# A change to a kernel

A Trainium2 kernel in raw Bass. Each change is traced through the code before it is run; then its result is given, and at the end why.

## The inputs

From the reference program:

~~~python
kernel_name = 'mk_decoder_postln_d2_seqx_r8_ce7ea5'
~~~

The reference program's inputs, by name, type and shape:

~~~text
x: float32 [4, 256, 256]
ctx_512: float32 [4, 256, 64]
L0_attn_Wqkv: float32 [768, 256]
L0_attn_bqkv: float32 [768]
L0_attn_Wout: float32 [256, 256]
L0_attn_bout: float32 [256]
L0_xattn_W_k: float32 [64, 64]
L0_xattn_b_k: float32 [64]
L0_xattn_ln_gamma: float32 [256]
L0_xattn_ln_beta: float32 [256]
L0_ffn_W_g: float32 [1024, 256]
L0_ffn_W_u: float32 [1024, 256]
L0_ffn_W_d: float32 [256, 1024]
L1_attn_wq: float32 [256, 2048]
L1_attn_bq: float32 [2048]
L1_attn_wkv: float32 [256, 1024]
L1_attn_bkv: float32 [1024]
L1_attn_wo: float32 [2048, 256]
L1_xattn_Wq: float32 [256, 256]
L1_xattn_Wkv_expand: float32 [512, 64]
L1_xattn_Wout: float32 [256, 256]
L1_ffn_gate_w: float32 [16, 256]
L1_ffn_expert_bias: float32 [16]
L1_ffn_w_gate: float32 [16, 128, 256]
L1_ffn_w_up: float32 [16, 128, 256]
L1_ffn_w_down: float32 [16, 256, 128]
L1_ffn_sw_gate: float32 [128, 256]
L1_ffn_sw_up: float32 [128, 256]
L1_ffn_sw_down: float32 [256, 128]
~~~

## The kernel

This version passes the check below. Parts that the changes do not touch are left out, as marked.

~~~python
from contextlib import ExitStack
import numpy as np
import concourse.bass as bass
from concourse import mybir
F32 = mybir.dt.float32
BF16 = mybir.dt.bfloat16
U32 = mybir.dt.uint32
ACT = mybir.ActivationFunctionType
ALU = mybir.AluOpType
AX = mybir.AxisListType
P = 128
B, S, D = 4, 256, 256
TILES = B * S // P
C = D // P
NH, HD = 16, 16
G, QPG, DW = 4, 4, 128
L = 64
FF = 1024
E, I, TOPK = 16, 128, 4
EPS_LN, EPS_X, EPS_F = 1e-5, 1e-6, 1e-8
NEG = -1e30
ROUND = 1.5 * 2.0 ** 23
AHEAD = 4
START = 1
UN = 12
UW = 12
N_P, N_PT = 4, 3
class Steps:
    def __init__(self, sem):
        self.sem = sem
    def done(self, u):
        return u + (1 + AHEAD)
    def free(self, u, ring):
        return u + (1 + AHEAD - ring)
class BankUses:
    def __init__(self):
        self.count = [START, START, START]
        self.turn = 0
        self.of = {}
    def take(self, key):
        n = self.turn
        self.of[key] = (n, self.count[n])
        self.count[n] += 1
        self.turn = (n + 1) % 3
        return self.of[key]
def build(nc, t, stop=6):
    ctx = ExitStack()
    with ctx:
        def sb(name, shape, dt=F32):
            return ctx.enter_context(nc.sbuf_tensor(name, shape, dt))
        def sem(name):
            return ctx.enter_context(nc.semaphore(name))
        X = sb("X", [P, TILES, D])
        XT = sb("XT", [P, C, B * S])
# ... lines 55 to 105 left out
        sg = sb("sg", [P, 2, 512])
        pr = sb("pr", [P, 2, 512])
        prT = sb("prT", [P, 4, 512])
        ww = sb("ww", [P, 2560])
        bw = sb("bw", [P, 8])
        bws = sb("bws", [P, 8])
        bvw = sb("bvw", [P, P])
        pes = sb("pes", [P, 2, S])
        peb = sb("peb", [P, 5, S])
        qw = sb("qw", [P, QPG, B * S])
        kw = sb("kw", [P, B * S])
        vw = sb("vw", [P, TILES, DW])
        aw = sb("aw", [P, 2, QPG, S])
        xq = sb("xq", [P, C, D])
        xkv = sb("xkv", [L, 2 * D])
        xo = sb("xo", [P, C, D])
        gw = sb("gw", [P, C, E])
        eb = sb("eb", [P, E])
        we = wqkv[:, :, :]
# ... lines 125 to 132 left out
        cws = sb("cws", [P, TILES, E])
        csum = sb("csum", [P, TILES])
        cinv = sb("cinv", [P, TILES])
        cw = sb("cw", [P, TILES, E])
        cwe = sb("cwe", [P, 2, TILES])
        raw = qw[:, :, :].rearrange("p (u c) n -> p u c n", u=2)
        hid = aw[:, :, :, :].rearrange("p a h n -> p (a h n)").rearrange("p (s n) -> p s n", s=4)
        def bank(name):
            return ctx.enter_context(nc.psum_tensor(name, [P, 512], F32))
        pS = [bank("pS0"), bank("pS1")]
        pT = bank("pT")
        pO = [bank("pO0"), bank("pO1")]
        pG = [bank("pG0"), bank("pG1"), bank("pG2")]
        ld = {k: sem("loaded_" + k) for k in ("x0", "x", "qkv", "a0", "x1", "ctx", "f", "w", "x2", "e",
                                              "wide", "wo", "exp0", "exp1")}
        consts = sem("consts")
        zeroed = sem("zeroed")
        gfull = [sem(f"general{n}_full") for n in range(3)]
        gread = [sem(f"general{n}_read") for n in range(3)]
        k_spread = [[sem(f"keys{j}{tl}_spread") for tl in range(C)] for j in range(2)]
        passed = {e: sem("passed_" + e) for e in ("dve", "pe", "sp")}
        score = Steps(sem("score_done"))
        maxed = Steps(sem("max_done"))
        exped = Steps(sem("exp_done"))
        recip = Steps(sem("recip_done"))
        normed = Steps(sem("norm_done"))
        transp = Steps(sem("transpose_done"))
        copied = Steps(sem("probT_done"))
# ... lines 161 to 173 left out
        e_step = sem("e_step")
        e_gu = Steps(sem("e_gate_up"))
        e_silu = Steps(sem("e_silu"))
        e_h = Steps(sem("e_hidden"))
        e_cw = sem("e_cw")
        stored = sem("stored")
        uses = BankUses()
        LOOP_USES = {3: (0, 16, G), 5: (2, 8, E // 2)}
        base = {}
        def loop_uses(sub, extra=0):
            first, per, count = LOOP_USES[sub]
            base[sub] = list(uses.count)
            for n in range(2):
                uses.count[n] += (first + per * count + extra) // 2
        def gk(sub, i, n):
            first, per, _ = LOOP_USES[sub]
            return i * (per // 2) + (base[sub][n % 2] + (first + n) // 2)
        def g_take(pe, k, n):
            pe.wait_ge(gread[n], k)
            return pG[n]
        def g_wait(eng, k, n):
            eng.wait_ge(gfull[n], k + 1)
            return pG[n]
        def g_result(eng, k, n):
            eng.wait_ge(gread[n], k + 1)
        def full(eng, *key):
            n, k = uses.of[key]
            return g_wait(eng, k, n), n
        def result(eng, *key):
            n, k = uses.of[key]
            g_result(eng, k, n)
        KINDS = (("first", 0), ("second", 0), ("second", 2))
        narrow_units = [(4 * hg + o, kind) for hg in range(4) for kind, o in KINDS]
        wide_units = [(o, kind) for b in range(B) for kind, o in KINDS]
        UNITS_AT = {0: 0, 3: B * UN, 4: B * UN + G * UW}
        OUTS_AT = {0: 0, 3: B * 2, 4: B * 2 + G * 8}
        def by_head(ap, kind):
            return ap.rearrange("p (h k) -> p h k", h=4 if kind == "first" else 2)
        FIRST_STEP = -13
        STEPS_END = {0: (B - 1) * UN + 53, 4: (B - 1) * UN + 22}
        LAST_AT = {0: 50, 4: 20}
        LAST_AT = {0: 50, 4: 20}
        LAST_AT = {0: 50, 4: 20}
        SPREADS = {0: 0, 4: B // 2}
        def tasks(sub, s):
            return [(b, s - UN * b) for b in range(B)]
        def unit(sub, s):
            if 0 <= s < B * UN:
                return s // UN, s % UN, UNITS_AT[sub] + s
            return None
        def f_unit(o, at):
            return (o - at) // 2 if 0 <= o - at < 8 and (o - at) % 2 == 0 else None
        LN_STEPS = [4, 3, 3, 3, 3, 3]
        block = ctx.enter_context(nc.Block())
        @block.tensor
        def _(pe):
# ... lines 230 to 233 left out
            def take(*key):
                n, k = uses.take(key)
                return g_take(pe, k, n), n
            def score_unit(sub, u0, u, b, h0, kind):
                pe.wait_ge(exped.sem, exped.free(u0 + u, 2))
                bank = pS[u % 2]
                v = by_head(bank[:, :], kind)
# ... lines 241 to 255 left out
            def transpose_unit(u0, u):
                pe.wait_ge(normed.sem, normed.done(u0 + u))
                pe.wait_ge(copied.sem, copied.free(u0 + u, 1))
                for q in range(4):
                    a = pe.transpose(pT[:, q * P:(q + 1) * P], prob[:, u % N_P, q * P:(q + 1) * P], ident[:, :])
                a.then_inc(transp.sem, 1)
# ... lines 262 to 278 left out
            def transpose_batch(src, *key):
                bank, n = take(*key)
                for c in range(C):
                    for q in range(2):
                        a = pe.transpose(bank[:, c * S + q * P:c * S + (q + 1) * P], src[:, q, c * P:(c + 1) * P], ident[:, :])
                a.then_inc(gfull[n], 1)
# ... lines 285 to 298 left out
            def project_values(sub, b):
                bank, n = take("v", sub, b)
                for q in range(2):
                    tok = b * S + q * P
                    if sub == 4:
                        a = pe.matmul(bank[:, q * D:(q + 1) * D], cx[:, tok:tok + P], xkv[:, D:2 * D], start=True, stop=True)
                    else:
                        for c in range(C):
                            a = pe.matmul(bank[:, q * D:(q + 1) * D], XT[:, c, tok:tok + P], wqkv[:, c, 2 * D:3 * D],
                                          start=c == 0, stop=c == 1)
                a.then_inc(gfull[n], 1)
            def out_projection(sub, b, wo):
                if sub == 0 and b == 0:
                    pe.wait_ge(ld["a0"], 64)
                pe.wait_ge(oread.sem, oread.done(OUTS_AT[sub] + 2 * b + 1))
                bank, n = take("out", sub, b)
                for q in range(2):
                    for c in range(C):
                        a = pe.matmul(bank[:, q * D:(q + 1) * D], an[:, b % 2, c, q * P:(q + 1) * P], wo[:, c, :],
                                      start=c == 0, stop=c == 1)
                a.then_inc(gfull[n], 1)
# ... lines 320 to 380 left out
            def stream(sub, wo):
                for s in range(FIRST_STEP, STEPS_END[sub]):
                    at = unit(sub, s)
                    if at is not None:
                        b, k, _ = at
                        if k == 0:
                            result(pe, "q", sub, b)
                            result(pe, "v", sub, b)
                        if k in (0, 6):
                            pe.wait_ge(k_spread[b % 2][k // 6], 8 * 16 * (SPREADS[sub] + b // 2 + 1))
                        score_unit(sub, UNITS_AT[sub], s, b, *narrow_units[k])
                    if unit(sub, s - 3) is not None:
                        transpose_unit(UNITS_AT[sub], s - 3)
                    at = unit(sub, s - 4)
                    if at is not None:
                        b, k, _ = at
                        value_unit(sub, UNITS_AT[sub], 2 * b + k // 6, OUTS_AT[sub], s - 4, k % 6 == 0, b, *narrow_units[k])
                    for b, o in tasks(sub, s):
                        if o == -11:
                            if sub == 0:
                                pe.wait_ge(ld["x" if b else "x0"], 16)
                            else:
                                pe.wait_ge(x_done[3], b + 1)
                            transpose_batch(X[:, 2 * b:2 * b + 2, :], "xT", sub, b)
                        if o == -10:
                            project(sub, b, "q")
                        if o == -9:
                            project(sub, b, "k")
                        if o == -8:
                            project_values(sub, b)
                        if o == 17:
                            out_projection(sub, b, wo)
                        if sub == 0 and stop > 1:
                            gated_softmax(b, o)
                        if sub == 0 and stop > 2:
                            feed_forward(b, o)
                        if o == LAST_AT[sub] and stop > (3 if sub == 0 else 5):
                            pe.wait_ge(x_done[2 if sub == 0 else 4], b + 1)
                            transpose_batch(X[:, 2 * b:2 * b + 2, :], "last", sub, b)
# ... lines 420 to 443 left out
            if stop > 3:
# ... lines 445 to 447 left out
                with pe.Fori(0, G) as g:
                    pe.wait_ge(ld["wide"], (g + 1) * 48)
                    for h in range(QPG + 1):
                        for half in range(2):
                            n = 2 * h + half
                            bank = g_take(pe, gk(3, g, n), n % 2)
                            for c in range(C):
                                w = ww[:, c * 512 + h * P:c * 512 + (h + 1) * P] if h < QPG else ww[:, 1024 + c * 256:1024 + c * 256 + P]
                                a = pe.matmul(bank[:, :], w, XT[:, c, half * 512:(half + 1) * 512], start=c == 0, stop=c == 1)
                            a.then_inc(gfull[n % 2], 1)
                    for half in range(2):
                        n = 10 + half
                        bank = g_take(pe, gk(3, g, n), n % 2)
                        for q in range(4):
                            for c in range(C):
                                a = pe.matmul(bank[:, q * P:(q + 1) * P], XT[:, c, (4 * half + q) * P:(4 * half + q + 1) * P],
                                              ww[:, 1024 + c * 256 + P:1024 + (c + 1) * 256], start=c == 0, stop=c == 1)
                        a.then_inc(gfull[n % 2], 1)
                    for n in (10, 11):
                        g_result(pe, gk(3, g, n), n % 2)
                    pe.wait_ge(ld["wo"], (g + 1) * 16)
                    wide_attention(g, ww[:, 1536:2560])
            if stop > 4:
                pe.wait_ge(ld["x2"], 48)
                stream(4, xo)
            if stop > 5:
                pe.wait_ge(ld["e"], 32)
                loop_uses(5, extra=4)
                for b in range(B):
                    result(pe, "last", 4, b)
                for n in (0, 1):
                    bank = g_take(pe, base[5][n], n)
                    for q in range(4):
                        for c in range(C):
                            tile = 4 * n + q
                            a = pe.matmul(bank[:, q * E:(q + 1) * E], XT[:, c, tile * P:(tile + 1) * P], gw[:, c, :],
                                          start=c == 0, stop=c == 1)
                    a.then_inc(gfull[n % 2], 1)
                def gate_up(v, q):
                    s, half = (q // 2) % 2, q % 2
                    pe.wait_ge(e_silu.sem, e_silu.free(v, 2))
                    pe.wait_ge(e_h.sem, e_h.free(v, 2))
                    for u, bank in ((0, pS[half]), (1, (pT, pG[2])[half])):
                        for c in range(C):
                            o = u * D + c * P
                            a = pe.matmul(bank[:, :], we[:, s, o:o + P], XT[:, c, half * 512:(half + 1) * 512], start=c == 0, stop=c == 1)
                    a.then_inc(e_gu.sem, 1)
                def down(i, v, q):
                    pe.wait_ge(e_h.sem, e_h.done(v))
                    for n in (2 * q, 2 * q + 1):
                        bank = g_take(pe, gk(5, i, n), n % 2)
                        for w in range(2):
                            o = (2 * (n % 2) + w) * P
                            a = pe.matmul(bank[:, w * D:(w + 1) * D], hid[:, q % 4, o:o + P], we[:, (q // 2) % 2, 2 * D:3 * D],
                                          start=True, stop=True)
                        a.then_inc(gfull[n % 2], 1)
                with pe.Fori(0, E // 2) as i:
                    for q in range(4 + 1):
                        if q < 4:
                            if q % 2 == 0:
                                pe.wait_ge(ld[f"exp{q // 2}"], (i + 1) * 16)
                            gate_up(i * 4 + q, q)
                        if q >= 1:
                            down(i, i * 4 + (q - 1), q - 1)
                pe.wait_ge(ld["exp0"], (E // 2 + 1) * 16)
                for q in range(2 + 1):
                    if q < 2:
                        gate_up(2 * E + q, q)
                    if q >= 1:
                        down(E // 2, 2 * E + q - 1, q - 1)
        @block.sync
        def _(sp):
            def load(dst, src, key):
                sp.dma_start(dst, src).then_inc(ld[key], 16)
            def spread_keys(sub, b):
                if sub == 4 or b >= 2:
                    last = UNITS_AT[4] + (b - 2) * UN + UN - 1 if sub == 4 and b >= 2 else (
                        B * UN - 1 if sub == 4 else (b - 2) * UN + UN - 1)
                    sp.wait_ge(score.sem, score.done(last))
                sp.wait_ge(zeroed, 2)
                result(sp, "k", sub, b)
                for tl in range(C):
                    for g in range(8):
                        sp.dma_start(kbd[16 * g:16 * g + 16, b % 2, tl, g, :],
                                     qk[16 * g:16 * g + 16, b % 2, 2 + tl, :]).then_inc(k_spread[b % 2][tl], 16)
            def load_group(g):
                load(ww[:, 0:1536], t["wwide"][g, :, 0:1536].rearrange("o p n -> p (o n)"), "wide")
                load(bw[:, :], t["bwide"][g, :, :].rearrange("o p n -> p (o n)"), "wide")
                load(bvw[:, :], t["bvwide"][g, :].rearrange("o n -> (o n)").partition_broadcast(P), "wide")
            def load_group_out(g):
                load(ww[:, 1536:2560], t["wwide"][g, :, 1536:2560].rearrange("o p n -> p (o n)"), "wo")
# ... lines 539 to 567 left out
            if stop > 3:
                with sp.Fori(1, G) as g:
                    sp.wait_ge(gfull[1], gk(3, g, 11) - 7)
                    sp.wait_ge(gread[1], gk(3, g, 11) - 7)
                    sp.sem_inc(passed["sp"], 1)
                    sp.wait_ge(w_bias, g * 2 + START)
                    load_group(bass.ds(g, 1))
                    sp.wait_ge(gfull[1], gk(3, g, 15) - 7)
                    load_group_out(bass.ds(g, 1))
            if stop > 5:
# ... lines 578 to 582 left out
            if stop > 5:
                with sp.Fori(1, E // 2) as i:
                    for s in range(2):
                        sp.wait_ge(gfull[1], gk(5, i, 4 * s + 3) - 3)
                        load(we[:, s, :], t["wexp"][bass.ds(i * 2 + s, 1), :, :].rearrange("o p n -> p (o n)"), f"exp{s}")
                sp.wait_ge(gfull[1], gk(5, E // 2, 3) - 3)
                load(we[:, 0, :], t["wexp"][E, :, :], "exp0")
            sp.wait_ge(x_done[stop - 1], B)
            sp.dma_start(t["out"].rearrange("(t p) d -> p t d", p=P), X[:, :, :]).then_inc(stored, 16)
            sp.wait_ge(stored, 16)
        @block.gpsimd
        def _(pool):
            pool.sem_inc(normed.sem, AHEAD)
            pool.memset(ident[:, :], 0.0).then_inc(consts, 1)
            pool.memset(tri[:, :, :], 0.0).then_inc(consts, 1)
            pool.memset(mhalf[:, :], -0.5).then_inc(consts, 1)
            pool.iota(iota[:, :], pattern=[[1, E]], base=0, channel_multiplier=0,
                      allow_small_or_imprecise_dtypes=True).then_inc(consts, 1)
            pool.wait_ge(consts, 2)
            pool.affine_select(out=ident[:, :], in_=ident[:, :], compare_op=ALU.not_equal, fill=1.0,
                               base=0, pattern=[[-1, P]], channel_multiplier=1).then_inc(consts, 1)
            pool.affine_select(out=tri[:, :, :], in_=tri[:, :, :], compare_op=ALU.is_ge, fill=NEG,
                               base=0, pattern=[[0, 4], [-1, P]], channel_multiplier=1).then_inc(consts, 1)
            pool.wait_ge(consts, 5)
            pool.tensor_copy(identb[:, :], ident[:, :]).then_inc(consts, 1)
            pool.memset(kbd[:, :, :, :, :], 0.0).then_inc(zeroed, 1)
            def norm(u0, u, kind):
                pool.wait_ge(recip.sem, recip.done(u0 + u))
                v = by_head(prob[:, u % N_P, :], kind)
                n = v.shape[1]
                pool.tensor_tensor(v, v, rinv[:, u % N_P, 0:n].unsqueeze(2).broadcast_to(list(v.shape)),
                                   ALU.mult).then_inc(normed.sem, 1)
            def ln_root(sub, b):
                pool.wait_ge(ln_step[sub], (b + 1) * LN_STEPS[sub])
                pool.tensor_tensor(rstd[:, b, :], veps[:, b, :], mhalf[:, 0:2], ALU.pow).then_inc(ln_rstd[sub], 1)
            def stream(sub):
                for s in range(FIRST_STEP, STEPS_END[sub]):
                    for b, o in tasks(sub, s):
                        if sub == 4 and o == -13:
                            ln_root(3, b)
                        if o == 18:
                            ln_root(sub, b)
                        if sub == 0 and stop > 1:
                            if o == 26:
                                pool.wait_ge(x1_step, 9 * b + 3)
                                pool.tensor_tensor(xrs[:, :], xve[:, :], mhalf[:, 0:2], ALU.pow).then_inc(x1_rstd, 1)
                            if o == 29:
                                ln_root(1, b)
                        if sub == 0 and stop > 2:
                            if o == 31:
                                pool.wait_ge(f_step, 11 * b + 3)
                                pool.tensor_tensor(frs[:, :], fve[:, :], mhalf[:, 0:2], ALU.pow).then_inc(f_rstd, 1)
                            if o == 48:
                                ln_root(2, b)
                    at = unit(sub, s - 1)
                    if at is not None:
                        norm(UNITS_AT[sub], s - 1, narrow_units[at[1]][1])
            stream(0)
            if stop > 3:
                with pool.Fori(0, G) as g:
                    for u in range(UW):
                        norm(g * UW + UNITS_AT[3], u, wide_units[u][1])
            if stop == 4:
                for b in range(B):
                    ln_root(3, b)
            if stop > 4:
                stream(4)
            if stop > 5:
                for b in range(B):
                    ln_root(5, b)
        @block.scalar
        def _(act):
            act.sem_inc(exped.sem, AHEAD)
            act.sem_inc(oread.sem, AHEAD)
            act.sem_inc(e_silu.sem, AHEAD)
            act.sem_inc(w_bias, START)
            def exp_unit(u0, u, kind):
                act.wait_ge(maxed.sem, maxed.done(u0 + u))
                act.wait_ge(transp.sem, transp.free(u0 + u, N_P))
                src, dst = by_head(pS[u % 2][:, :], kind), by_head(prob[:, u % N_P, :], kind)
                for h in range(src.shape[1]):
                    e = act.activation(dst[:, h, :], src[:, h, :], ACT.Exp, bias=nmax[:, u % N_P, h:h + 1],
                                       accum_out=rsum[:, u % N_P, h:h + 1])
                e.then_inc(exped.sem, 1)
            def evacuate_out(sub, s):
                at = unit(sub, s)
                if at is None or at[1] % 6 != 5:
                    return
                b, k, u = at
                act.wait_ge(pved.sem, pved.done(u))
                if b >= 2:
                    full(act, "out", sub, b - 2)
                elif sub == 4:
                    full(act, "out", 0, b + 2)
                act.activation(an[:, b % 2, k // 6, :], pO[k // 6][:, 0:S], ACT.Copy).then_inc(oread.sem, 1)
# ... lines 678 to 691 left out
            def key_tiles(sub, b):
                if sub == 4 or b >= 2:
                    for tl in range(C):
                        act.wait_ge(k_spread[b % 2][tl], 8 * 16 * (SPREADS[sub] + b // 2))
                bank, n = full(act, "k", sub, b)
                if sub == 0:
                    for m in range(2):
                        a = act.activation(qk[:, b % 2, 2 + m, :], bank[:, m * S:(m + 1) * S], ACT.Identity,
                                           bias=bqk[:, 2 + m:3 + m])
                else:
                    a = act.activation(qk[:, b % 2, 2:4, :], bank[:, :].rearrange("p (m s) -> p m s", m=2), ACT.Copy)
                a.then_inc(gread[n], 1)
# ... lines 704 to 739 left out
            def sign_weights(s):
                if s == 0:
                    act.wait_ge(ld["f"], 48)
                if s < 4:
                    act.activation(sgu[:, s // 2, s % 2, :], raw[:, s // 2, s % 2, :], ACT.Sign).then_inc(signs, 1)
                else:
                    part = slice(4 * (s - 4), 4 * (s - 3))
                    act.activation(wd[:, part, :], wd[:, part, :], ACT.Sign).then_inc(signs, 1)
            def stream(sub):
                for s in range(FIRST_STEP, STEPS_END[sub]):
                    for b, o in tasks(sub, s):
                        if o == -9:
                            query_tiles(sub, b)
                        if o == -8:
                            key_tiles(sub, b)
                        if sub == 0 and stop > 1:
                            gated_softmax(b, o)
                        if sub == 0 and stop > 2:
                            feed_forward(b, o)
                    if sub == 0 and stop > 2 and 12 <= s < 18:
                        sign_weights(s - 12)
                    at = unit(sub, s)
                    if at is not None:
                        exp_unit(UNITS_AT[sub], s, narrow_units[at[1]][1])
                    evacuate_out(sub, s - 5)
# ... lines 765 to 783 left out
            if stop > 3:
                act.wait_ge(ld["w"], 16)
                with act.Fori(0, G) as g:
                    act.wait_ge(ld["wide"], (g + 1) * 48)
                    act.wait_ge(gread[1], gk(3, g, 9) - 7)
                    act.wait_ge(gread[0], gk(3, g, 8) - 7)
                    act.activation(bws[:, :], bw[:, :], ACT.Copy, scale=DW ** -0.5).then_inc(w_bias, 1)
                    act.wait_ge(w_bias, g * 2 + (START + 1))
                    for h in range(QPG + 1):
# ... lines 793 to 798 left out
            if stop > 5:
                for n in (0, 1):
                    bank = g_wait(act, base[5][n], n)
                    act.activation(sc_[:, 4 * n:4 * (n + 1), :], bank[:, 0:4 * E].rearrange("p (t e) -> p t e", e=E),
                                   ACT.Sigmoid).then_inc(gread[n % 2], 1)
                def silu_unit(v, q):
                    act.wait_ge(e_gu.sem, e_gu.done(v))
                    act.wait_ge(e_h.sem, e_h.free(v, 2))
                    act.activation(sg[:, q % 2, :], pS[q % 2][:, :], ACT.Silu).then_inc(e_silu.sem, 1)
                with act.Fori(0, E // 2) as i:
                    for q in range(4):
                        silu_unit(i * 4 + q, q)
                for q in range(2):
                    silu_unit(2 * E + q, q)
        @block.vector
        def _(dve):
            for st in (maxed, recip, copied, e_h):
                dve.sem_inc(st.sem, AHEAD)
            for st in gread:
                dve.sem_inc(st, START)
            dve.memset(vn[:, :, :, :, :], 0.0).then_inc(zeroed, 1)
            def max_unit(u0, u, kind):
                dve.wait_ge(score.sem, score.done(u0 + u))
                v = by_head(pS[u % 2][:, :], kind)
                dve.reduce_max(nmax[:, u % N_P, 0:v.shape[1]], v, AX.X, negate=True).then_inc(maxed.sem, 1)
            def recip_unit(u0, u, kind):
                dve.wait_ge(exped.sem, exped.done(u0 + u))
                dve.wait_ge(normed.sem, normed.free(u0 + u, N_P))
                n = 4 if kind == "first" else 2
                dve.reciprocal(rinv[:, u % N_P, 0:n], rsum[:, u % N_P, 0:n]).then_inc(recip.sem, 1)
            def copy_unit(u0, u):
                dve.wait_ge(transp.sem, transp.done(u0 + u))
                dve.wait_ge(pved.sem, pved.free(u0 + u, N_PT))
                dve.tensor_copy(probT[:, u % N_PT, :], pT[:, :]).then_inc(copied.sem, 1)
            def ln_stats(sub, b):
                at = b * LN_STEPS[sub] + LN_STEPS[sub] - 3
                if sub > 0:
                    dve.wait_ge(x_done[sub - 1], b + 1)
                if at > 0:
                    dve.wait_ge(ln_step[sub], at)
                for q in range(2):
                    a = dve.bn_stats(stat[:, b, q, :], X[:, 2 * b + q, :])
                a.then_inc(ln_step[sub], 1)
                dve.wait_ge(ln_step[sub], at + 1)
                for q in range(2):
                    a = dve.bn_aggr(mv[:, b, q, :], stat[:, b, q, :])
                a.then_inc(ln_step[sub], 1)
                dve.wait_ge(ln_step[sub], at + 2)
                dve.tensor_scalar(veps[:, b, :], mv[:, b, :, 1], EPS_LN, None, ALU.add).then_inc(ln_step[sub], 1)
            def ln_apply(sub, b):
                dve.wait_ge(ln_rstd[sub], b + 1)
                for q in range(2):
                    a = dve.tensor_scalar(X[:, 2 * b + q, :], X[:, 2 * b + q, :], mv[:, b, q, 0:1], rstd[:, b, q:q + 1],
                                          ALU.subtract, ALU.mult)
                a.then_inc(x_done[sub], 1)
            def add_out(sub, b):
                if sub == 0 and b == 0:
                    dve.wait_ge(ld["a0"], 64)
                    dve.wait_ge(ld["x1"], 48)
                bank, n = full(dve, "out", sub, b)
                xb = X[:, 2 * b:2 * b + 2, :]
                dve.tensor_tensor(xb, bank[:, :].rearrange("p (t d) -> p t d", t=2), xb, ALU.add).then_inc(gread[n], 1)
                result(dve, "out", sub, b)
                if sub == 0:
                    dve.tensor_tensor(xb, xb, bout[:, :].unsqueeze(1).broadcast_to([P, 2, D]), ALU.add).then_inc(ln_step[0], 1)
                ln_stats(sub, b)
            def copy_xT(b, *key):
                bank, n = full(dve, *key)
                dve.tensor_copy(XT[:, :, b * S:(b + 1) * S], bank[:, :].rearrange("p (c s) -> p c s", c=C)).then_inc(gread[n], 1)
# ... lines 868 to 994 left out
            def stream(sub):
                for s in range(FIRST_STEP, STEPS_END[sub]):
                    for b, o in tasks(sub, s):
                        if sub == 4 and o == -13:
                            dve.wait_ge(gread[b % 2], gk(3, G - 1, 12 + b) + 1)
                            ln_stats(3, b)
                        if sub == 4 and o == -12:
                            ln_apply(3, b)
                        if o == -10:
                            copy_xT(b, "xT", sub, b)
                        if o == -7:
                            values(sub, b)
                        if o == 18:
                            add_out(sub, b)
                        if o == 19:
                            ln_apply(sub, b)
                        if sub == 0 and stop > 1:
                            gated_softmax(b, o)
                        if sub == 0 and stop > 2:
                            feed_forward(b, o)
                        if o == LAST_AT[sub] + 1 and stop > (3 if sub == 0 else 5):
                            copy_xT(b, "last", sub, b)
                    at = unit(sub, s)
                    if at is not None:
                        max_unit(UNITS_AT[sub], s, narrow_units[at[1]][1])
                    at = unit(sub, s - 1)
                    if at is not None:
                        recip_unit(UNITS_AT[sub], s - 1, narrow_units[at[1]][1])
                    if unit(sub, s - 3) is not None:
                        copy_unit(UNITS_AT[sub], s - 3)
# ... lines 1025 to 1076 left out
            if stop > 5:
# ... lines 1078 to 1089 left out
                a.then_inc(e_step, 1)
                dve.wait_ge(e_step, 3)
                dve.tensor_copy(topf[:, :, :], topi[:, :, :]).then_inc(e_step, 1)
                dve.wait_ge(e_step, 4)
                dve.wait_ge(consts, 4)
                for q in range(TOPK):
                    a = dve.tensor_tensor(eq[:, :, q, :], iota[:, :].unsqueeze(1).broadcast_to(wide),
                                          topf[:, :, q:q + 1].broadcast_to(wide), ALU.is_equal)
                a.then_inc(e_step, 1)
                dve.wait_ge(e_step, 5)
                dve.tensor_reduce(pick[:, :, :], eq[:, :, :, :].rearrange("p t k e -> p t e k"), AX.X, ALU.add).then_inc(e_step, 1)
                dve.wait_ge(e_step, 6)
                dve.tensor_tensor(cws[:, :, :], pick[:, :, :], sc_[:, :, :], ALU.mult).then_inc(e_step, 1)
                dve.wait_ge(e_step, 7)
                dve.tensor_reduce(csum[:, :], cws[:, :, :], AX.X, ALU.add).then_inc(e_step, 1)
                dve.wait_ge(e_step, 8)
                dve.reciprocal(cinv[:, :], csum[:, :]).then_inc(e_step, 1)
                dve.wait_ge(e_step, 9)
                dve.tensor_tensor(cw[:, :, :], cws[:, :, :], cinv[:, :].unsqueeze(2).broadcast_to(wide), ALU.mult).then_inc(e_step, 1)
                dve.wait_ge(e_step, 10)
                def hidden(v, q):
                    dve.wait_ge(e_silu.sem, e_silu.done(v))
                    dve.tensor_tensor(hid[:, q % 4, :], (pT, pG[2])[q % 2][:, :], sg[:, q % 2, :], ALU.mult).then_inc(e_h.sem, 1)
                def combine(i, q):
                    for n in (2 * q, 2 * q + 1):
                        k = gk(5, i, n)
                        bank = g_wait(dve, k, n % 2)
                        dve.wait_ge(gread[n % 2], k)
                        for w in range(2):
                            tile = 4 * (q % 2) + 2 * (n % 2) + w
                            a = dve.scalar_tensor_tensor(X[:, tile, :], bank[:, w * D:(w + 1) * D],
                                                         cwe[:, (q // 2) % 2, tile:tile + 1], X[:, tile, :],
                                                         ALU.mult, ALU.add)
                        a.then_inc(gread[n % 2], 1)
                with dve.Fori(0, E // 2) as i:
                    dve.wait_ge(gread[1], gk(5, i, 1))
                    for s in range(2):
                        a = dve.tensor_copy(cwe[:, s, :], cw[:, :, bass.ds(i * 2 + s, 1)].rearrange("p t o -> p (t o)"))
                    a.then_inc(e_cw, 1)
                    dve.wait_ge(e_cw, i + 1)
                    for q in range(4 + 1):
                        if q < 4:
                            hidden(i * 4 + q, q)
                        if q >= 1:
                            combine(i, q - 1)
                dve.wait_ge(gread[1], gk(5, E // 2, 1))
                dve.memset(cwe[:, 0, :], 1.0).then_inc(e_cw, 1)
                dve.wait_ge(e_cw, E // 2 + 1)
                for q in range(2 + 1):
                    if q < 2:
                        hidden(2 * E + q, q)
                    if q >= 1:
                        combine(E // 2, q - 1)
                for n in (2, 3):
                    g_result(dve, gk(5, E // 2, n), n % 2)
                for b in range(B):
                    ln_stats(5, b)
                for b in range(B):
                    ln_apply(5, b)
def position_table():
    pos = np.arange(S, dtype=np.float32)[:, None]
    i = np.arange(0, DW, 2, dtype=np.float32)
    ang = pos * np.exp(-(np.log(np.float32(10000.0)) * i / np.float32(DW))).astype(np.float32)
    pe = np.zeros((S, DW), np.float32)
    pe[:, 0::2] = np.sin(ang)
    pe[:, 1::2] = np.cos(ang)
    return np.ascontiguousarray(np.stack([pe.T * np.float32(DW ** -0.5), pe.T], axis=1))
# ... lines 1157 to 1162 left out
    def expert(wg, wu, wd):
        n = wg.shape[0]
        up = [w.reshape(n, I, C, P).transpose(0, 3, 2, 1).reshape(n, P, C * I) for w in (wg, wu)]
        return np.concatenate([*up, wd.transpose(0, 2, 1)], axis=2)
# ... lines 1167 to 1194 left out
def kernel(**inputs):
    from concourse import bacc
    from concourse.bass_utils import run_bass_kernel_spmd as run
    arrays = layouts({k: np.asarray(v) for k, v in inputs.items()})
    nc = bacc.Bacc("TRN2", target_bir_lowering=False, num_devices=1)
    t = {k: nc.dram_tensor(f"in_{k}", v.shape, mybir.dt.from_np(v.dtype), kind="ExternalInput").ap()
         for k, v in arrays.items()}
    t["out"] = nc.dram_tensor("out", (B * S, D), F32, kind="ExternalOutput").ap()
    build(nc, t)
    res = run(nc, [{f"in_{k}": v for k, v in arrays.items()}], core_ids=[0])
    return res.results[0]["out"].reshape(B, S, D)
~~~

## The check

Each version is built for the chip and then run in the instruction-level simulator with its race detector on. The run must end, and the outputs must be finite and agree with the reference within bounds. A version can fail by a data race, a semaphore race, a deadlock, NaN or inf, wrong values, a read of memory that it has not written, or a refusal by the build. The simulator fills memory that was never written with NaN and refuses most reads of bytes that still belong to an earlier tile. The race detector takes semaphore waits and drains, with what follows from them, as order. Queue order serves between TensorE's matmuls and transposes, except in the row-tile case below; on another engine it does not order a compute instruction's write after an earlier compute instruction's read, whatever the distance. It also counts as data races, when nothing orders them, two engines on one PSUM bank and 32-partition quadrant, reads included; two matmuls from different row tiles of one tiling mode into one bank and quadrant; and two Pool instructions in which different Q7 cores both read or both write the same 16 partitions, the cores being counted from each operand's start partition. A wait on an engine's compute instruction covers its earlier compute instructions. Most reads of SBUF or PSUM bytes last written under another tensor's name are refused, padding included.

## Change 1, to the kernel above

~~~diff
--- before.py
+++ after.py
@@ -3,6 +3,7 @@
 import concourse.bass as bass
 from concourse import mybir
 F32 = mybir.dt.float32
+F32R = mybir.dt.float32r
 BF16 = mybir.dt.bfloat16
 U32 = mybir.dt.uint32
 ACT = mybir.ActivationFunctionType
@@ -106,16 +107,9 @@
         sg = sb("sg", [P, 2, 512])
         pr = sb("pr", [P, 2, 512])
         prT = sb("prT", [P, 4, 512])
-        ww = sb("ww", [P, 2560])
         bw = sb("bw", [P, 8])
         bws = sb("bws", [P, 8])
         bvw = sb("bvw", [P, P])
-        pes = sb("pes", [P, 2, S])
-        peb = sb("peb", [P, 5, S])
-        qw = sb("qw", [P, QPG, B * S])
-        kw = sb("kw", [P, B * S])
-        vw = sb("vw", [P, TILES, DW])
-        aw = sb("aw", [P, 2, QPG, S])
         xq = sb("xq", [P, C, D])
         xkv = sb("xkv", [L, 2 * D])
         xo = sb("xo", [P, C, D])
@@ -133,10 +127,22 @@
         cws = sb("cws", [P, TILES, E])
         csum = sb("csum", [P, TILES])
         cinv = sb("cinv", [P, TILES])
-        cw = sb("cw", [P, TILES, E])
+        cw = sb("cw", [P, TILES, E + 1])
         cwe = sb("cwe", [P, 2, TILES])
+        with ExitStack() as early:
+            def sb_early(name, shape):
+                return early.enter_context(nc.sbuf_tensor(name, shape, F32))
+            ww = sb_early("ww", [P, 2560])
+            pes = sb_early("pes", [P, 2, S])
+            peb = sb_early("peb", [P, 5, S])
+            qw = sb_early("qw", [P, QPG, B * S])
+            kw = sb_early("kw", [P, B * S])
+            vw = sb_early("vw", [P, TILES, DW])
+            aw = sb_early("aw", [P, 2, QPG, S])
+        XTr = sb("XTr", [P, 2, C, B * S], F32R)
+        hid = sb("hid", [P, 4, 2, 512], F32R)
+        wr = sb("wr", [P, 2, 2, 3 * D], F32R)
         raw = qw[:, :, :].rearrange("p (u c) n -> p u c n", u=2)
-        hid = aw[:, :, :, :].rearrange("p a h n -> p (a h n)").rearrange("p (s n) -> p s n", s=4)
         def bank(name):
             return ctx.enter_context(nc.psum_tensor(name, [P, 512], F32))
         pS = [bank("pS0"), bank("pS1")]
@@ -150,7 +156,7 @@
         gfull = [sem(f"general{n}_full") for n in range(3)]
         gread = [sem(f"general{n}_read") for n in range(3)]
         k_spread = [[sem(f"keys{j}{tl}_spread") for tl in range(C)] for j in range(2)]
-        passed = {e: sem("passed_" + e) for e in ("dve", "pe", "sp")}
+        passed = {e: sem("passed_" + e) for e in ("dve", "pe", "pool", "sp")}
         score = Steps(sem("score_done"))
         maxed = Steps(sem("max_done"))
         exped = Steps(sem("exp_done"))
@@ -175,19 +181,26 @@
         e_gu = Steps(sem("e_gate_up"))
         e_silu = Steps(sem("e_silu"))
         e_h = Steps(sem("e_hidden"))
+        e_hi = Steps(sem("e_hidden_high"))
+        e_lo = Steps(sem("e_hidden_low"))
         e_cw = sem("e_cw")
+        xt_parts = sem("xt_parts")
+        gu_parts = sem("gate_up_parts")
+        down_parts = sem("down_parts")
         stored = sem("stored")
         uses = BankUses()
-        LOOP_USES = {3: (0, 16, G), 5: (2, 8, E // 2)}
+        LOOP_USES = {3: (0, 16, G), 5: (2, 4, E + 1)}
         base = {}
-        def loop_uses(sub, extra=0):
+        def loop_uses(sub):
             first, per, count = LOOP_USES[sub]
             base[sub] = list(uses.count)
             for n in range(2):
-                uses.count[n] += (first + per * count + extra) // 2
+                uses.count[n] += (first + per * count) // 2
         def gk(sub, i, n):
             first, per, _ = LOOP_USES[sub]
             return i * (per // 2) + (base[sub][n % 2] + (first + n) // 2)
+        def down_k(v):
+            return v + (base[5][1] + 1)
         def g_take(pe, k, n):
             pe.wait_ge(gread[n], k)
             return pG[n]
@@ -214,6 +227,9 @@
         LAST_AT = {0: 50, 4: 20}
         LAST_AT = {0: 50, 4: 20}
         LAST_AT = {0: 50, 4: 20}
+        LAST_AT = {0: 50, 4: 20}
+        LAST_AT = {0: 50, 4: 20}
+        LAST_AT = {0: 50, 4: 20}
         SPREADS = {0: 0, 4: B // 2}
         def tasks(sub, s):
             return [(b, s - UN * b) for b in range(B)]
@@ -223,6 +239,7 @@
             return None
         def f_unit(o, at):
             return (o - at) // 2 if 0 <= o - at < 8 and (o - at) % 2 == 0 else None
+        PASSES = [(0, 0), (1, 0), (0, 1)]
         LN_STEPS = [4, 3, 3, 3, 3, 3]
         block = ctx.enter_context(nc.Block())
         @block.tensor
@@ -472,7 +489,7 @@
                 stream(4, xo)
             if stop > 5:
                 pe.wait_ge(ld["e"], 32)
-                loop_uses(5, extra=4)
+                loop_uses(5)
                 for b in range(B):
                     result(pe, "last", 4, b)
                 for n in (0, 1):
@@ -488,33 +505,37 @@
                     pe.wait_ge(e_silu.sem, e_silu.free(v, 2))
                     pe.wait_ge(e_h.sem, e_h.free(v, 2))
                     for u, bank in ((0, pS[half]), (1, (pT, pG[2])[half])):
-                        for c in range(C):
+                        for m, (pw, px) in enumerate(PASSES * C):
+                            c = m // 3
                             o = u * D + c * P
-                            a = pe.matmul(bank[:, :], we[:, s, o:o + P], XT[:, c, half * 512:(half + 1) * 512], start=c == 0, stop=c == 1)
+                            a = pe.matmul(bank[:, :], wr[:, s, pw, o:o + P], XTr[:, px, c, half * 512:(half + 1) * 512],
+                                          start=m == 0, stop=m == 3 * C - 1)
                     a.then_inc(e_gu.sem, 1)
-                def down(i, v, q):
-                    pe.wait_ge(e_h.sem, e_h.done(v))
-                    for n in (2 * q, 2 * q + 1):
-                        bank = g_take(pe, gk(5, i, n), n % 2)
+                def down(v, q):
+                    pe.wait_ge(e_lo.sem, e_lo.done(v))
+                    for n in range(2):
+                        bank = g_take(pe, down_k(v), n)
                         for w in range(2):
-                            o = (2 * (n % 2) + w) * P
-                            a = pe.matmul(bank[:, w * D:(w + 1) * D], hid[:, q % 4, o:o + P], we[:, (q // 2) % 2, 2 * D:3 * D],
-                                          start=True, stop=True)
-                        a.then_inc(gfull[n % 2], 1)
+                            o = (2 * n + w) * P
+                            for m, (ph, pw) in enumerate(PASSES):
+                                a = pe.matmul(bank[:, w * D:(w + 1) * D], hid[:, q % 4, ph, o:o + P],
+                                              wr[:, (q // 2) % 2, pw, 2 * D:3 * D], start=m == 0, stop=m == 2)
+                        a.then_inc(gfull[n], 1)
+                pe.wait_ge(xt_parts, 2 * B)
+                pe.wait_ge(gu_parts, 2)
+                gate_up(0, 0)
+                gate_up(1, 1)
                 with pe.Fori(0, E // 2) as i:
-                    for q in range(4 + 1):
-                        if q < 4:
-                            if q % 2 == 0:
-                                pe.wait_ge(ld[f"exp{q // 2}"], (i + 1) * 16)
-                            gate_up(i * 4 + q, q)
-                        if q >= 1:
-                            down(i, i * 4 + (q - 1), q - 1)
-                pe.wait_ge(ld["exp0"], (E // 2 + 1) * 16)
-                for q in range(2 + 1):
-                    if q < 2:
-                        gate_up(2 * E + q, q)
-                    if q >= 1:
-                        down(E // 2, 2 * E + q - 1, q - 1)
+                    for q in range(4):
+                        if q % 2 == 0:
+                            pe.wait_ge(gu_parts, i * 4 + (q + 4))
+                        gate_up(i * 4 + (q + 2), q + 2)
+                        if q % 2 == 0:
+                            pe.wait_ge(down_parts, i * 4 + (q + 2))
+                        down(i * 4 + q, q)
+                pe.wait_ge(down_parts, 2 * E + 2)
+                for q in range(2):
+                    down(2 * E + q, q)
         @block.sync
         def _(sp):
             def load(dst, src, key):
@@ -583,9 +604,12 @@
             if stop > 5:
                 with sp.Fori(1, E // 2) as i:
                     for s in range(2):
-                        sp.wait_ge(gfull[1], gk(5, i, 4 * s + 3) - 3)
+                        sp.wait_ge(gu_parts, i * 4 + (2 * s - 2))
+                        sp.wait_ge(down_parts, i * 4 + (2 * s - 2))
+                        sp.sem_inc(passed["sp"], 1)
                         load(we[:, s, :], t["wexp"][bass.ds(i * 2 + s, 1), :, :].rearrange("o p n -> p (o n)"), f"exp{s}")
-                sp.wait_ge(gfull[1], gk(5, E // 2, 3) - 3)
+                sp.wait_ge(gu_parts, 2 * E - 2)
+                sp.wait_ge(down_parts, 2 * E - 2)
                 load(we[:, 0, :], t["wexp"][E, :, :], "exp0")
             sp.wait_ge(x_done[stop - 1], B)
             sp.dma_start(t["out"].rearrange("(t p) d -> p t d", p=P), X[:, :, :]).then_inc(stored, 16)
@@ -622,6 +646,12 @@
                             ln_root(3, b)
                         if o == 18:
                             ln_root(sub, b)
+                        if sub == 4 and o == 22 and stop > 5:
+                            result(pool, "last", 4, b)
+                            high, low, x = (ap[:, :, b * S:(b + 1) * S] for ap in (XTr[:, 0], XTr[:, 1], XT))
+                            pool.tensor_copy(high, x).then_inc(xt_parts, 1)
+                            pool.wait_ge(xt_parts, 2 * b + 1)
+                            pool.tensor_tensor(low, x, high, ALU.subtract).then_inc(xt_parts, 1)
                         if sub == 0 and stop > 1:
                             if o == 26:
                                 pool.wait_ge(x1_step, 9 * b + 3)
@@ -648,6 +678,31 @@
             if stop > 4:
                 stream(4)
             if stop > 5:
+                def split(e, s, cols, sem_):
+                    k = 2 * e
+                    pool.sem_inc(passed["pool"], 1)
+                    pool.tensor_copy(wr[:, s, 0, cols], we[:, s, cols]).then_inc(sem_, 1)
+                    pool.wait_ge(sem_, k + 1)
+                    pool.tensor_tensor(wr[:, s, 1, cols], we[:, s, cols], wr[:, s, 0, cols], ALU.subtract).then_inc(sem_, 1)
+                GU, DOWN = slice(0, 2 * D), slice(2 * D, 3 * D)
+                for e in range(2):
+                    pool.wait_ge(ld[f"exp{e}"], 16)
+                    split(e, e, GU, gu_parts)
+                    split(e, e, DOWN, down_parts)
+                def split_gu(e, s):
+                    pool.wait_ge(ld[f"exp{s}"], e * 8 + (16 - 8 * s))
+                    pool.wait_ge(e_gu.sem, e_gu.done(e * 2 - 3))
+                    split(e, s, GU, gu_parts)
+                def split_down(e, s):
+                    pool.wait_ge(gfull[1], down_k(e * 2 - 3) + 1)
+                    split(e, s, DOWN, down_parts)
+                with pool.Fori(1, E // 2) as i:
+                    split_gu(i * 2, 0)
+                    split_down(i * 2, 0)
+                    split_gu(i * 2 + 1, 1)
+                    split_down(i * 2 + 1, 1)
+                split_gu(E, 0)
+                split_down(E, 0)
                 for b in range(B):
                     ln_root(5, b)
         @block.scalar
@@ -655,6 +710,7 @@
             act.sem_inc(exped.sem, AHEAD)
             act.sem_inc(oread.sem, AHEAD)
             act.sem_inc(e_silu.sem, AHEAD)
+            act.sem_inc(e_hi.sem, AHEAD)
             act.sem_inc(w_bias, START)
             def exp_unit(u0, u, kind):
                 act.wait_ge(maxed.sem, maxed.done(u0 + u))
@@ -801,18 +857,25 @@
                     bank = g_wait(act, base[5][n], n)
                     act.activation(sc_[:, 4 * n:4 * (n + 1), :], bank[:, 0:4 * E].rearrange("p (t e) -> p t e", e=E),
                                    ACT.Sigmoid).then_inc(gread[n % 2], 1)
-                def silu_unit(v, q):
+                def silu_half(v, q):
                     act.wait_ge(e_gu.sem, e_gu.done(v))
                     act.wait_ge(e_h.sem, e_h.free(v, 2))
                     act.activation(sg[:, q % 2, :], pS[q % 2][:, :], ACT.Silu).then_inc(e_silu.sem, 1)
+                def hidden_high(v, q):
+                    act.wait_ge(e_h.sem, e_h.done(v))
+                    act.wait_ge(gfull[1], down_k(v - 4) + 1)
+                    act.activation(hid[:, q % 4, 0, :], pr[:, q % 2, :], ACT.Copy).then_inc(e_hi.sem, 1)
+                silu_half(0, 0)
+                silu_half(1, 1)
+                hidden_high(0, 0)
                 with act.Fori(0, E // 2) as i:
                     for q in range(4):
-                        silu_unit(i * 4 + q, q)
-                for q in range(2):
-                    silu_unit(2 * E + q, q)
+                        silu_half(i * 4 + (q + 2), q + 2)
+                        hidden_high(i * 4 + (q + 1), q + 1)
+                hidden_high(2 * E + 1, 1)
         @block.vector
         def _(dve):
-            for st in (maxed, recip, copied, e_h):
+            for st in (maxed, recip, copied, e_h, e_lo):
                 dve.sem_inc(st.sem, AHEAD)
             for st in gread:
                 dve.sem_inc(st, START)
@@ -1105,43 +1168,51 @@
                 dve.wait_ge(e_step, 8)
                 dve.reciprocal(cinv[:, :], csum[:, :]).then_inc(e_step, 1)
                 dve.wait_ge(e_step, 9)
-                dve.tensor_tensor(cw[:, :, :], cws[:, :, :], cinv[:, :].unsqueeze(2).broadcast_to(wide), ALU.mult).then_inc(e_step, 1)
-                dve.wait_ge(e_step, 10)
+                dve.tensor_tensor(cw[:, :, 0:E], cws[:, :, :], cinv[:, :].unsqueeze(2).broadcast_to(wide), ALU.mult).then_inc(e_step, 1)
+                dve.memset(cw[:, :, E:E + 1], 1.0).then_inc(e_step, 1)
+                dve.wait_ge(e_step, 11)
                 def hidden(v, q):
                     dve.wait_ge(e_silu.sem, e_silu.done(v))
-                    dve.tensor_tensor(hid[:, q % 4, :], (pT, pG[2])[q % 2][:, :], sg[:, q % 2, :], ALU.mult).then_inc(e_h.sem, 1)
-                def combine(i, q):
-                    for n in (2 * q, 2 * q + 1):
-                        k = gk(5, i, n)
-                        bank = g_wait(dve, k, n % 2)
-                        dve.wait_ge(gread[n % 2], k)
+                    dve.wait_ge(e_hi.sem, e_hi.free(v, 2))
+                    dve.wait_ge(e_lo.sem, e_lo.free(v, 2))
+                    dve.tensor_tensor(pr[:, q % 2, :], (pT, pG[2])[q % 2][:, :], sg[:, q % 2, :], ALU.mult).then_inc(e_h.sem, 1)
+                def hidden_low(v, q):
+                    dve.wait_ge(e_h.sem, e_h.done(v))
+                    dve.wait_ge(e_hi.sem, e_hi.done(v))
+                    dve.tensor_tensor(hid[:, q % 4, 1, :], pr[:, q % 2, :], hid[:, q % 4, 0, :], ALU.subtract).then_inc(e_lo.sem, 1)
+                def combine(v, q):
+                    for n in range(2):
+                        bank = g_wait(dve, down_k(v), n)
+                        dve.wait_ge(gread[n], down_k(v))
                         for w in range(2):
-                            tile = 4 * (q % 2) + 2 * (n % 2) + w
+                            tile = 4 * (q % 2) + 2 * n + w
                             a = dve.scalar_tensor_tensor(X[:, tile, :], bank[:, w * D:(w + 1) * D],
                                                          cwe[:, (q // 2) % 2, tile:tile + 1], X[:, tile, :],
                                                          ALU.mult, ALU.add)
-                        a.then_inc(gread[n % 2], 1)
+                        a.then_inc(gread[n], 1)
+                def expert_weights(e, s):
+                    return dve.tensor_copy(cwe[:, s, :], cw[:, :, e].rearrange("p t o -> p (t o)"))
+                hidden(0, 0)
+                hidden(1, 1)
+                hidden_low(0, 0)
                 with dve.Fori(0, E // 2) as i:
-                    dve.wait_ge(gread[1], gk(5, i, 1))
+                    dve.wait_ge(gread[1], down_k(i * 4))
                     for s in range(2):
-                        a = dve.tensor_copy(cwe[:, s, :], cw[:, :, bass.ds(i * 2 + s, 1)].rearrange("p t o -> p (t o)"))
+                        a = expert_weights(bass.ds(i * 2 + s, 1), s)
                     a.then_inc(e_cw, 1)
                     dve.wait_ge(e_cw, i + 1)
-                    for q in range(4 + 1):
-                        if q < 4:
-                            hidden(i * 4 + q, q)
-                        if q >= 1:
-                            combine(i, q - 1)
-                dve.wait_ge(gread[1], gk(5, E // 2, 1))
-                dve.memset(cwe[:, 0, :], 1.0).then_inc(e_cw, 1)
+                    for q in range(4):
+                        hidden(i * 4 + (q + 2), q + 2)
+                        hidden_low(i * 4 + (q + 1), q + 1)
+                        combine(i * 4 + q, q)
+                hidden_low(2 * E + 1, 1)
+                dve.wait_ge(gread[1], down_k(2 * E))
+                expert_weights(slice(E, E + 1), 0).then_inc(e_cw, 1)
                 dve.wait_ge(e_cw, E // 2 + 1)
-                for q in range(2 + 1):
-                    if q < 2:
-                        hidden(2 * E + q, q)
-                    if q >= 1:
-                        combine(E // 2, q - 1)
-                for n in (2, 3):
-                    g_result(dve, gk(5, E // 2, n), n % 2)
+                for q in range(2):
+                    combine(2 * E + q, q)
+                for n in range(2):
+                    g_result(dve, down_k(2 * E + 1), n)
                 for b in range(B):
                     ln_stats(5, b)
                 for b in range(B):
~~~

### Trace

1. The diff, hunk by hunk.
 - `F32R` is added.
 - ww, pes, peb, qw, kw, vw and aw move into a nested `early` stack that closes at once. XTr, hid and wr (F32R) are allocated after it. cw gains a 17th column.
 - `passed["pool"]`, e_hi, e_lo, xt_parts, gu_parts and down_parts are new.
 - LOOP_USES[5] becomes (2, 4, 17), and `down_k` is added.
 - LAST_AT is repeated with the same values. PASSES is added.
 - PE: gate_up and down use three passes over wr, XTr and hid. gate_up runs two units ahead.
 - SP: expert reloads wait on gu_parts and down_parts.
 - Pool: at `o == 22` of stream 4, XT is split into XTr. Later, we is split into wr.
 - ACT: silu_half and hidden_high. DVE: hidden to pr, hidden_low, combine, and the seventeenth weight column.

2. Space. Bytes per partition released: ww 10240, pes 2048, peb 5120, qw 16384, kw 4096, vw 4096, aw 8192, which is 50176. New: XTr 2·2·1024·4 = 16384, hid 4·2·512·4 = 16384, wr 2·2·768·4 = 12288, which is 45056. The new set fits in the old set's place. cw grows by 32 bytes. Space is no concern.

3. Aliasing: does XTr overwrite ww, pes or peb while they are in use? Those buffers serve substep 3. Pool writes XTr only after `result(pool, "last", 4, b)`. That wait needs the DVE copy, which follows the PE transpose, which PE issues after all of its substep 3 work. DVE's own uses of those buffers precede its copy too. PE's reads of ww are covered, because a wait on an engine's compute instruction covers its earlier compute instructions. The deciding uses in wide_attention are partly left out, so the remainder is not judged.

4. PSUM counts. Routing uses `base[5][n]`; `down_k(0)` = base + 1. Each unit takes one use on each of banks 0 and 1, so 34 units plus one routing use make 35. `(2 + 4*17)//2` = 35. Is bank 0 using `base[5][1]` a fault? `down_k` takes the bank 1 base for both banks, so equality of the two is required. "last" for four batches and the rotation decide this, and earlier keys lie partly in omitted lines. The old `gk` kept the bases separate for each bank. The equality cannot be formed from the printed lines, so this stays a small open risk.

5. Expert pipeline, first trip i=0. PE has issued gate_up(0) and gate_up(1). At q=0 it waits gu_parts ≥ 4, which Pool reaches after splitting experts 0 and 1. gate_up(2) needs e_h ≥ 2+5-2 = 5, that is, unit 0 multiplied. `down_parts` ≥ 2 holds, and down(0) waits e_lo ≥ 5. At q=2 it waits gu_parts ≥ 6. Pool's split_gu(2, 0) needs exp0 ≥ 2·8+16 = 32 and e_gu ≥ done(1) = 6. SP's reload at i=1, s=0 waits 4-2 = 2 on both counters, which holds. No cycle is found there.

6. Middle and last trips. At i=4, PE's q=2 waits gu_parts ≥ 22, which is eleven experts split (0 to 10); gate_up(20) uses expert 10, so it matches. split_down(e) waits for `down_k(2e-3)+1`, which is unit 2e-3, the last reader of expert e-2's slot. At the end, split_gu(16, 0) waits exp0 ≥ 128+16 = 144, and nine loads give 144. PE's final `down_parts` ≥ 34 equals 17·2. These counts agree.

7. hid and pr reuse. hidden(v) waits for e_hi and e_lo of v-2, which are the readers of pr[v%2]. hidden_high(v) waits for down(v-4), the last reader of hid[v%4]. For v=0 the target is below the routing use, and hid has no earlier reader. Both slots are guarded.

8. Operand legality. Pool's new instructions touch only SBUF. Banks are written by PE and read by ACT and DVE. wr, XTr and hid are all written as F32R by Pool, ACT or DVE before any matmul reads them, provided every split instruction runs. The Trainium skill does not say how fp32r operands must be produced.

9. Does every XTr split run? Pool's block sits under `if sub == 4 and o == 22 and stop > 5`, inside `for s in range(FIRST_STEP, STEPS_END[sub])`. tasks gives `o = s - 12*b`. STEPS_END[4] = (4-1)·12+22 = 58, so s runs from -13 to 57.
 - b=0: s=22, runs; xt_parts reaches 2.
 - b=1: s=34, runs; 4.
 - b=2: s=46, runs; 6.
 - b=3: s=58 is needed, but the last s is 57, where o is 21. The block is not emitted.

10. Could something else cover batch 3? The DVE copy is at `LAST_AT[4] + 1` = 21, so s=57, which is inside the range; the old range was just long enough for it. The diff repeats LAST_AT and leaves STEPS_END as it was. After `stream(4)`, Pool's next printed lines are the weight splits, which increment only gu_parts and down_parts. No other printed line increments xt_parts; its final value is 6.

11. The consumer: `pe.wait_ge(xt_parts, 2 * B)` asks for 8, ahead of gate_up(0, 0). It cannot be met. PE stops there. ACT's silu_half(0, 0) waits e_gu.done(0), and DVE's hidden(0, 0) waits e_silu. Pool finishes experts 0 and 1, then in split_gu(2, 0) waits for exp0 and e_gu. SP can pass its first reload but later needs gu_parts beyond 4. x_done[5] is never reached. Every engine remains waiting.

12. Ranking. The missing fourth split stops the run on every schedule. It precedes any PE read of unwritten XTr for tokens 768 to 1023, since the wait guards those reads. Step 4's equality comes after this wait for `down`, so it is met later. A build refusal over F32R has no support in the printed lines. The forecast is a hang at PE's wait on xt_parts, with the count standing at 6 of 8.

Verdict before the run: it deadlocks (chance of passing: 3 in 100).

### Result

The version deadlocked.

~~~text
DeadlockException: Deadlock detected!
simulate(): machine quiescent with 5 timeline(s) still parked — deadlock:
  The program has branches, so an instruction said to be still to come may never run.
  Core 0: PE is stuck at I-2514 (EventSemaphore, just before kernel.py:511): xt_parts (Sem172) is 6 and must be >= 8. Everything found on this core that adds to it has run; PL I-3306 (TensorTensor, kernel.py:654) is the last in program order.
  Core 0: PL is stuck at I-3350 (EventSemaphore, just before kernel.py:684): e_gate_up (Sem166) is 4 and must be >= 6. PE I-2527 (Matmult, kernel.py:511) would add 1, but comes 13 instructions after I-2514, where PE is stuck; 5 more instructions would add to it.
  Core 0: ACT is stuck at I-4262 (EventSemaphore, just before kernel.py:863): e_gate_up (Sem166) is 4 and must be >= 5. PE I-2527 (Matmult, kernel.py:511) would add 1, but comes 13 instructions after I-2514, where PE is stuck; 5 more instructions would add to it.
  Core 0: SP is stuck at I-2955 (EventSemaphore, just before kernel.py:542): gate_up_parts (Sem173) is 4 and must be >= 6. PL I-3351 (TensorCopy, kernel.py:684) would add 1, but comes 1 instruction after I-3350, where PL is stuck; 5 more instructions would add to it.
  Core 0: DVE is stuck at I-6014 (EventSemaphore, just before kernel.py:1178): e_silu (Sem167) is 4 and must be >= 5. ACT I-4263 (Activation, kernel.py:863) would add 1, but comes 2 instructions after I-4262, where ACT is stuck; 5 more instructions would add to it.
~~~

## Trying a fix

Steps 9 to 11 found this fault: `xt_parts` stands at 6 and PE needs 8 because batch 3's split, at `o == 22`, requires `s == 58`. A repair must emit that split after batch 3's copy, so `STEPS_END[4]` has to include step 58.

~~~diff
--- before.py
+++ after.py
@@ -224,5 +224,5 @@
             return ap.rearrange("p (h k) -> p h k", h=4 if kind == "first" else 2)
         FIRST_STEP = -13
-        STEPS_END = {0: (B - 1) * UN + 53, 4: (B - 1) * UN + 22}
+        STEPS_END = {0: (B - 1) * UN + 53, 4: (B - 1) * UN + 23}
         LAST_AT = {0: 50, 4: 20}
         LAST_AT = {0: 50, 4: 20}
~~~

Step 58 gives batch 3 offset 22, so Pool adds its two counts and PE's wait for 8 is met. The printed parts of the other streams have no task at offsets 22, 34, 46 or 58 in substep 4, and no unit that late. The remaining risk is what the hang hid: the shared bank base in `down_k`, the aliased buffers and the F32R operands. The expert counts otherwise agree, which favours a pass. Chance of passing: 88 in 100.

The patched version passed the check.

The run shows that changing `STEPS_END` alone is enough to pass the check; the patched version was not run on a chip. The patch cures the fault: batch 3's part of XTr is now also written. It gives up no part of the change. The try was too strict in saying that `STEPS_END[4]` has to include step 58: by the printed lines the split could instead move to `o == 21`, still behind its wait for the copy; that was not tried.

## Why change 1 failed

A wait above the sum of all increments can never be met. This rule comes from the code and the message. Before the change, the printed work of substep 4 ended at offset 21, within the loop's range, and PE had no count of splits to wait for. A chip would hang as well, since no instruction supplies the missing two.

The trace in hindsight. The forecast before the first run was right. Step 9 decided it, and steps 10 and 11 completed it; steps 9 and 11 hold. One clause of step 10 is false: the weight splits also increment `passed["pool"]`, which leaves its count of `xt_parts` as it is. The blocked waits foreseen for ACT, DVE, Pool and SP match the message.

Step 3 rested partly on the left-out lines of `wide_attention`. Step 4 left open whether bank 0 may use `base[5][1]`. The failing run stopped before any `down`, so it settles nothing there. The patched version keeps `down_k` unchanged and passes, which settles that doubt for the check. It also keeps the F32R operands of step 8 and the reuse of memory in step 3, so those pass the check too.

To carry over. When work is added at a new offset inside a software-pipelined step loop, compute the last offset that the last batch reaches under the loop's exclusive end. Then compare the increments actually emitted with the full count that the consumer waits for.
